# A change to a kernel

A Trainium2 kernel in Tile for eight cores. Each change is traced through the code before it is run; then its result is given, and at the end why.

## The inputs

From the reference program:

~~~python
kernel_name = 'mk_xattn_seq_d2_seqx_r4_f786ad'
~~~

The reference program's inputs, by name, type and shape, before any split over the cores:

~~~text
x: bfloat16 [16, 112, 256]
ctx_768: bfloat16 [16, 375, 192]
L0_xattn_Wq1: bfloat16 [256, 1024]
L0_xattn_Wk1: bfloat16 [256, 1024]
L0_xattn_Wv1: bfloat16 [256, 1024]
L0_xattn_Wo1: bfloat16 [1024, 256]
L0_xattn_bo1: bfloat16 [256]
L0_xattn_Wq2: bfloat16 [256, 1024]
L0_xattn_Wk2: bfloat16 [192, 1024]
L0_xattn_Wv2: bfloat16 [192, 1024]
L0_xattn_Wo2: bfloat16 [1024, 256]
L0_xattn_bo2: bfloat16 [256]
L0_xattn_Wp: bfloat16 [256, 2048]
L0_xattn_bp: bfloat16 [2048]
L0_xattn_Wf: bfloat16 [1024, 256]
L0_xattn_bf: bfloat16 [256]
L0_xattn_g1: bfloat16 [256]
L0_xattn_b1: bfloat16 [256]
L0_xattn_g2: bfloat16 [256]
L0_xattn_b2: bfloat16 [256]
L0_xattn_g3: bfloat16 [256]
L0_xattn_b3: bfloat16 [256]
L1_xattn_Wq: bfloat16 [256, 256]
L1_xattn_bq: bfloat16 [256]
L1_xattn_Wk: bfloat16 [192, 256]
L1_xattn_bk: bfloat16 [256]
L1_xattn_Wv: bfloat16 [192, 256]
L1_xattn_bv: bfloat16 [256]
L1_xattn_Wo: bfloat16 [256, 256]
L1_xattn_bo: bfloat16 [256]
L1_xattn_ln_g: bfloat16 [256]
L1_xattn_ln_b: bfloat16 [256]
L1_xattn_W1: bfloat16 [256, 1024]
L1_xattn_b1: bfloat16 [1024]
L1_xattn_W2: bfloat16 [1024, 256]
L1_xattn_b2: bfloat16 [256]
~~~

## The kernel

This version passes the check below.

~~~python
import contextlib
from concourse import bass, mybir
from concourse.masks import make_identity
BF = mybir.dt.bfloat16
F32 = mybir.dt.float32
I32 = mybir.dt.int32
AF = mybir.ActivationFunctionType
OP = mybir.AluOpType
ACT = mybir.EngineType.Activation
POOL = mybir.EngineType.Pool
DVE = mybir.EngineType.DVE
PE = mybir.EngineType.PE
PSUM = bass.MemoryType.PSUM
NB = 2
T = 112
KT = 125
NH = 16
EPS = 1e-5
LO, HI = 1e-25, 1e25
def input_shard_spec():
    ax = ("core_a", "core_b", "hbm")
    return {"x": (ax, None, None), "ctx_768": (ax, None, None)}
def weave(*lists):
    items = []
    for n, l in enumerate(lists):
        for i, f in enumerate(l):
            items.append(((i + 0.5) / len(l), n, i, f))
    for it in sorted(items, key=lambda t: t[:3]):
        it[3]()
def run(*fs):
    for f in fs:
        if isinstance(f, (list, tuple)):
            run(*f)
        else:
            f()
def kernel(tc, ins, outs):
    nc = tc.nc
    out = outs[0]
    W = lambda l, n: ins["L%d_xattn_%s" % (l, n)]
    with contextlib.ExitStack() as es:
        wp = es.enter_context(tc.sbuf_pool(name="w", bufs=1))
        kp = es.enter_context(tc.sbuf_pool(name="work", bufs=2))
        psS = es.enter_context(tc.tile_pool(name="psS", bufs=2, space=PSUM))
        psV = es.enter_context(tc.tile_pool(name="psV", bufs=2, space=PSUM))
        psM = es.enter_context(tc.tile_pool(name="psM", bufs=2, space=PSUM))
        x_bf = wp.tile([T, NB, 256], BF, name="x_bf")
        nc.sync.dma_start(out=x_bf[:], in_=ins["x"].rearrange("b t f -> t b f"))
        ctx = wp.tile([KT, NB, 3, 192], BF, name="ctx")
        nc.sync.dma_start(out=ctx[:], in_=ins["ctx_768"].rearrange("b (k p) f -> p b k f", p=KT))
        rowsA = wp.tile([8, 128], BF, name="rowsA")
        for i, n in enumerate(("g1", "b1", "g2", "b2")):
            nc.sync.dma_start(out=rowsA[2 * i:2 * i + 2, :], in_=W(0, n).rearrange("(c p) -> c p", p=128))
        def loadw(l, n):
            w = W(l, n)
            kk, m = w.shape
            if kk == 192:
                t = wp.tile([128, 2, m], BF, name="w%d%s" % (l, n))
                for f in range(2):
                    nc.sync.dma_start(out=t[:, f, :], in_=w[64 * f:64 * f + 128, :])
                return t
            t = wp.tile([128, kk // 128, m], BF, name="w%d%s" % (l, n))
            nc.sync.dma_start(out=t[:], in_=w.rearrange("(k p) m -> p k m", p=128))
            return t
        wk2 = loadw(0, "Wk2")
        wq1 = loadw(0, "Wq1")
        wk1 = loadw(0, "Wk1")
        wv1 = loadw(0, "Wv1")
        wv2 = loadw(0, "Wv2")
        wo1 = loadw(0, "Wo1")
        wq2 = loadw(0, "Wq2")
        wo2 = loadw(0, "Wo2")
        lwk = loadw(1, "Wk")
        lwv = loadw(1, "Wv")
        wpp = loadw(0, "Wp")
        wf = loadw(0, "Wf")
        lwq = loadw(1, "Wq")
        lwo = loadw(1, "Wo")
        lw1 = loadw(1, "W1")
        lw2 = loadw(1, "W2")
        mhalf = wp.tile([128, 2], F32, name="mhalf")
        nc.vector.memset(mhalf[:], -0.5)
        warm = wp.tile([128, 2], F32, name="warm")
        nc.scalar.activation(warm[:], mhalf[:], AF.Exp)
        ident = wp.tile([128, 128], BF, name="ident")
        make_identity(nc, ident[:])
        mask = wp.tile([128, 2, T], BF, name="mask")
        iot = wp.tile([128, 1], I32, name="iot")
        nc.gpsimd.iota(iot[:], pattern=[[0, 1]], base=0, channel_multiplier=1)
        def make_mask():
            modd_i = wp.tile([128, 1], I32, name="modd_i")
            nc.vector.tensor_scalar(modd_i[:], iot[:], 4, 1, OP.logical_shift_right, OP.bitwise_and)
            modd = wp.tile([128, 1], F32, name="modd")
            nc.vector.tensor_copy(modd[:], modd_i[:])
            nc.vector.memset(mask[:], 1.0)
            nc.vector.tensor_scalar(mask[:, 1, :], mask[:, 1, :], modd[:], None, OP.mult)
            nc.vector.tensor_tensor(out=mask[:, 0, :], in0=mask[:, 0, :], in1=mask[:, 1, :], op=OP.subtract)
        later = [("bp", 0, 16), ("bq", 1, 2), ("bk", 1, 2), ("b1", 1, 8), ("g3", 0, 2), ("b3", 0, 2),
                 ("ln_g", 1, 2), ("ln_b", 1, 2), ("bv", 1, 2)]
        rows = wp.tile([128, 128], BF, name="rows")
        zer = wp.tile([128, 512], BF, name="zer")
        nc.vector.memset(zer[:].bitcast(F32), 0.0)
        nc.vector.memset(rows[:].bitcast(F32), 0.0)
        col = {("g1", 0): 0, ("b1", 0): 2, ("g2", 0): 4, ("b2", 0): 6}
        r = 0
        for n, l, c in later:
            col[(n, l)] = 8 + r
            r += c
        def load_rows():
            for n, l, c in later:
                r = col[(n, l)] - 8
                nc.gpsimd.dma_start(out=rows[r:r + c, :], in_=W(l, n).rearrange("(c p) -> c p", p=128))
        nrow = r
        vcol = wp.tile([128, 8 + nrow], F32, name="vcol")
        def vc(n, l, i):
            c = col[(n, l)] + i
            return vcol[:, c:c + 1]
        def vcolA():
            pt = psM.tile([128, 8], BF, name="mm")
            nc.tensor.transpose(pt[:], rowsA[:], ident[:8, :8])
            nc.vector.tensor_copy(vcol[:, 0:8], pt[:])
        def vcolB():
            pt = psM.tile([128, 128], BF, name="mm")
            nc.tensor.transpose(pt[:], rows[:], ident[:])
            nc.vector.tensor_copy(vcol[:, 8:8 + nrow], pt[:, 0:nrow])
        def bias_mm(ps, n, l, i, cnt, cols, start):
            c = col[(n, l)] + i - 8
            nc.tensor.matmul(ps, rows[:], ident[:, c:c + cnt].unsqueeze(2).broadcast_to([128, cnt, cols]), start=start, stop=False, skip_group_check=True)
        ctxT = wp.tile([128, 2, NB, 384], BF, name="ctxT")
        nc.vector.memset(ctxT[0:64, 1, :, :].rearrange("p b s -> p (b s)").bitcast(F32), 0.0)
        nc.vector.memset(ctxT[:, 0, :, 375:384], 0.0)
        nc.vector.memset(ctxT[64:128, 1, :, 375:384], 0.0)
        k1 = [wp.tile([128, 8, 128], BF, name="k1_%d" % b) for b in range(NB)]
        PB = [wp.tile([128, 3, NH, 128], BF, name="P%d" % b) for b in range(NB)]
        Vs1 = [wp.tile([T, NH, 65], BF, name="Vs1_%d" % b) for b in range(NB)]
        Vs2 = wp.tile([KT, NB, 3, NH, 65], BF, name="Vs2")
        Vs3 = wp.tile([KT, NB, 3, NH, 17], BF, name="Vs3")
        for b in range(NB):
            nc.vector.memset(k1[b][:, :, T:128], 0.0)
            nc.vector.memset(Vs1[b][:, :, 64:65], 1.0)
        for b in range(NB):
            nc.vector.memset(PB[b][:, 0, :, T:128], 0.0)
        for b in range(NB):
            nc.vector.memset(PB[b][:, 1:3, :, T:128].rearrange("p a b c -> p (a b) c"), 0.0)
        nc.vector.memset(Vs2[:, :, :, :, 64:65].rearrange("p a k b c -> p (a k b) c"), 1.0)
        nc.vector.memset(Vs3[:, :, :, :, 16:17].rearrange("p a k b c -> p (a k b) c"), 1.0)
        bc = {}
        def bcasts():
            for l, n in ((0, "bo1"), (0, "bo2"), (0, "bf"), (1, "bo"), (1, "b2")):
                t = wp.tile([T, 256], BF, name="bc%d%s" % (l, n))
                nc.gpsimd.dma_start(out=t[:], in_=W(l, n)[:].unsqueeze(0).broadcast_to([T, 256]))
                bc[(l, n)] = t
        def evac(o, i, eng):
            if eng == "v":
                nc.vector.tensor_copy(o, i)
            else:
                nc.scalar.copy(o, i)
        def ctx_T(b, f):
            pa = psM.tile([128, 3, 128], BF, name="mm")
            for k in range(3):
                nc.tensor.transpose(pa[:, k, :KT], ctx[:, b, k, f * 64:f * 64 + 128], ident[:KT, :KT])
            lo = 64 * f
            evac(ctxT[lo:, f, b, 0:375].rearrange("p (k t) -> p k t", k=3), pa[lo:, :, :KT], "av"[f])
        K2 = wp.tile([128, 8, NB, 384], BF, name="K2")
        K3 = wp.tile([128, 2, NB, 384], BF, name="K3")
        def k_proj2(m, eng):
            ps = psS.tile([128, 2, 512], F32, name="s")
            for f in range(2):
                for b in range(NB):
                    nc.tensor.matmul(ps[:, b, 0:384], wk2[:, f, m * 128:(m + 1) * 128], ctxT[:, f, b, :], start=(f == 0), stop=(f == 1))
            evac(K2[:, m, :, :], ps[:, :, 0:384], eng)
        def k_half2(b, m):
            ps = psM.tile([128, 384], F32, name="mm")
            for f in range(2):
                nc.tensor.matmul(ps[:], wk2[:, f, m * 128:(m + 1) * 128], ctxT[:, f, b, :], start=(f == 0), stop=(f == 1))
            evac(K2[:, m, b, :], ps[:], "v")
        def k_proj3(b, m):
            ps = psM.tile([128, 384], F32, name="mm")
            bias_mm(ps[:].unsqueeze(1), "bk", 1, m, 1, 384, True)
            for f in range(2):
                nc.tensor.matmul(ps[:], lwk[:, f, m * 128:(m + 1) * 128], ctxT[:, f, b, :], start=False, stop=(f == 1), skip_group_check=True)
            evac(K3[:, m, b, :], ps[:], "av"[b])
        def v_half2(b, k, n):
            ps = psM.tile([128, 512], F32, name="mm")
            for f in range(2):
                nc.tensor.matmul(ps[:], ctxT[:, f, b, k * KT:k * KT + 128], wv2[:, f, n * 512:(n + 1) * 512], start=(f == 0), stop=(f == 1))
            evac(Vs2[:, b, k, n * 8:n * 8 + 8, 0:64], ps[:KT, :].rearrange("p (h d) -> p h d", h=8), "v")
        def v_proj2(b, k, eng):
            ps = psS.tile([128, 2, 512], F32, name="s")
            for f in range(2):
                for n in range(2):
                    nc.tensor.matmul(ps[:, n, :], ctxT[:, f, b, k * KT:k * KT + 128], wv2[:, f, n * 512:(n + 1) * 512], start=(f == 0), stop=(f == 1))
            evac(Vs2[:, b, k, :, 0:64], ps[:KT, :, :].rearrange("p n (h d) -> p (n h) d", h=8), eng)
        def v_proj3(b, k, eng):
            ps = psV.tile([128, 256], F32, name="pv")
            for f in range(2):
                nc.tensor.matmul(ps[:], ctxT[:, f, b, k * KT:k * KT + 128], lwv[:, f, :], start=(f == 0), stop=(f == 1))
            evac(Vs3[:, b, k, :, 0:16], ps[:KT, :].rearrange("p (h d) -> p h d", h=NH), eng)
        rdens = wp.tile([T, 3, NB, NH], F32, name="rdens")
        fin = [wp.tile([T, 256], BF, name="fin%d" % b) for b in range(NB)]
        every = [wp.tile([T, 8, 256], BF, name="every%d" % b) for b in range(NB)]
        ones = wp.tile([T, 128], BF, name="ones")
        nc.vector.memset(ones[:], 1.0)
        cnt_i = wp.tile([1, 1], I32, name="cnt_i")
        NR = 3 * NB * NH
        ok = wp.tile([T, NR], BF, name="ok")
        okn = wp.tile([T, NH + 1], BF, name="okn")
        okb = wp.tile([T, 1], BF, name="okb")
        def in_range(dst, c0, c1):
            rd = rdens[:].rearrange("p l b h -> p (l b h)")[:, c0:c1]
            nc.vector.tensor_scalar(dst, rd, LO, None, OP.is_ge)
            nc.vector.scalar_tensor_tensor(dst, rd, HI, dst, OP.is_le, OP.mult)
        def check_dens0():
            in_range(ok[:, 0:NR - NH], 0, NR - NH)
            with nc.allow_low_precision("counts up to 96 are exact in bf16"):
                nc.vector.tensor_reduce(out=okn[:, NH:NH + 1], in_=ok[:, 0:NR - NH], op=OP.add, axis=mybir.AxisListType.X)
        def check_dens():
            in_range(okn[:, 0:NH], NR - NH, NR)
            with nc.allow_low_precision("counts up to 96 are exact in bf16"):
                nc.vector.tensor_reduce(out=okb[:], in_=okn[:], op=OP.add, axis=mybir.AxisListType.X)
            pc = psV.tile([128, 1], F32, name="pv")
            nc.tensor.matmul(pc[:], ones[:], okb[:], start=True, stop=True)
            nc.vector.tensor_copy(cnt_i[:], pc[0:1, :])
        def chain(b, kp, bt, guard=False):
            S = {}
            st = {}
            def ln_stat(src):
                s6 = kp.tile([T, 6], F32, name="st" + bt)
                mv = kp.tile([T, 2], F32, name="mv" + bt)
                rs = kp.tile([T, 1], F32, name="rs" + bt)
                nc.vector.bn_stats(s6[:], src)
                nc.vector.bn_aggr(mv[:], s6[:])
                nc.vector.tensor_scalar_add(mv[:, 1:2], mv[:, 1:2], EPS)
                nc.gpsimd.tensor_tensor(out=rs[:], in0=mv[:, 1:2], in1=mhalf[:T, 0:1], op=OP.pow)
                st["ln"] = (src, mv, rs)
            def ln_norm():
                src, mv, rs = st["ln"]
                st["xn"] = kp.tile([T, 256], BF, name="xn" + bt)
                nc.vector.tensor_scalar(st["xn"][:], src, mv[:, 0:1], rs[:], OP.subtract, OP.mult)
            def transp(xn, g=None, bb=None):
                pt = psM.tile([128, 2, T], BF, name="mm")
                dst = kp.tile([128, 2, T], BF, name="xT" + bt)
                for k in range(2):
                    nc.tensor.transpose(pt[:, k, :], xn[:, k * 128:(k + 1) * 128], ident[:T, :T])
                if g is None:
                    evac(dst[:], pt[:], "v")
                else:
                    for k in range(2):
                        nc.vector.tensor_scalar(dst[:, k, :], pt[:, k, :], vc(g[0], g[1], k), vc(bb[0], bb[1], k), OP.mult, OP.add)
                return dst
            def o_proj(OT, w, nk, res, dst):
                ps = psM.tile([T, 256], F32, name="mm")
                for k in range(nk):
                    st["mm"] = nc.tensor.matmul(ps[:], OT[:, k, :], w[:, k, :], start=(k == 0), stop=(k == nk - 1))
                nc.vector.tensor_tensor(out=dst, in0=ps[:], in1=res, op=OP.add)
                return ps
            def resb(src, bias, tag):
                t = kp.tile([T, 256], F32, name="rb" + tag + bt, bufs=1)
                nc.gpsimd.tensor_tensor(out=t[:], in0=src, in1=bias[:], op=OP.add)
                return t
            P = PB[b]
            def proj_step(w, dst, m, eng):
                def f():
                    ps = psM.tile([128, 4, T], F32, name="mm")
                    xT = st["xT"]
                    for j in range(4):
                        for k in range(2):
                            nc.tensor.matmul(ps[:, j, :], w[:, k, (m + j) * 128:(m + j + 1) * 128], xT[:, k, :], start=(k == 0), stop=(k == 1))
                    evac(dst()[:, m:m + 4, 0:T], ps[:], eng)
                return f
            def row_max(heads):
                mx = kp.tile([T, NH], F32, name="mx" + bt)
                for grp in heads:
                    ps = psS.tile([128, 2, 512], F32, name="s")
                    for h, j, l, r, pos in grp:
                        kw = {"tile_position": pos} if pos else {}
                        n = r.shape[1]
                        nc.tensor.matmul(ps[:T, j, 0:n], l, r, start=True, stop=True, **kw)
                    for h, j, l, r, pos in grp:
                        nc.vector.tensor_reduce(out=mx[:, h:h + 1], in_=ps[:T, j, 0:r.shape[1]], op=OP.max, axis=mybir.AxisListType.X)
                mneg = kp.tile([T, 128], BF, name="mneg" + bt)
                nc.vector.memset(mneg[:], 0.0)
                nc.vector.tensor_scalar(mneg[:, 0:NH], mx[:], -1.0, None, OP.mult)
                pt = psM.tile([128, T], BF, name="mm")
                nc.tensor.transpose(pt[:], mneg[:], ident[:T, :T])
                mT = kp.tile([128, T], BF, name="mT" + bt)
                nc.vector.tensor_copy(mT[:], pt[:])
                st["mT"] = mT
            def sub_max(o, h, stop):
                nc.tensor.matmul(o, ident[:, h:h + 1].broadcast_to([128, 128]), st["mT"][:], start=False, stop=stop, skip_group_check=True)
            def max64(kslice, nk, kt_n):
                def f():
                    kf = lambda m: K2[:, m, b, 0:KT * 3] if kt_n == 3 else k1[b][:, m, 0:T]
                    row_max([[(2 * m + j, j, st["q"][j * 64:(j + 1) * 64, m, :], kf(m)[j * 64:(j + 1) * 64, :], None) for j in range(2)]
                             for m in range(8)])
                return f
            def exp_steps(kslice, nk, kt_n):
                def step(k, hf):
                    def f():
                        qT = st["q"]
                        ps = psS.tile([128, 2, 512], F32, name="s")
                        for i in range(4):
                            m = hf * 4 + i
                            for j in range(2):
                                st["mm"] = nc.tensor.matmul(ps[:, j, i * T:(i + 1) * T], kslice(m, k)[j * 64:(j + 1) * 64, :],
                                                 qT[j * 64:(j + 1) * 64, m, :], start=(i == 0), stop=(i == 3 and not guard), skip_group_check=True)
                        if guard:
                            for i in range(4):
                                for j in range(2):
                                    sub_max(ps[:, j, i * T:(i + 1) * T], 2 * (hf * 4 + i) + j, i == 3)
                        nc.scalar.activation(P[:nk, k, hf * 8:hf * 8 + 8, 0:T].rearrange("p (j i) q -> p j i q", j=2),
                                             ps[:nk, :, 0:4 * T].rearrange("p j (i q) -> p j i q", i=4), AF.Exp, scale=0.125)
                    return f
                return ([max64(kslice, nk, kt_n)] if guard else []) + [step(k, hf) for hf in range(2) for k in range(kt_n)]
            def pv_steps(li, nk, kt_n, V, engs):
                def mm(g):
                    def f():
                        if g == 0:
                            st["OT"] = kp.tile([128, 8, T], BF, name="OT" + bt, bufs=1)
                        pv = psV.tile([128, 4, 65], F32, name="pv")
                        for i in range(4):
                            m, j = 2 * g + i // 2, i % 2
                            slot = (m // 4) * 8 + j * 4 + m % 4
                            for k in range(kt_n):
                                nc.tensor.matmul(pv[:, i, :], P[:nk, k, slot, :], V(k, 2 * m + j), start=(k == 0), stop=(k == kt_n - 1))
                        rc = rdens[:, li, b, g * 4:g * 4 + 4]
                        nc.vector.reciprocal(rc, pv[:T, :, 64])
                        O = kp.tile([T, 4, 64], BF, name="O" + bt)
                        nc.vector.tensor_tensor(out=O[:], in0=pv[:T, :, 0:64], in1=rc.unsqueeze(2).broadcast_to([T, 4, 64]), op=OP.mult)
                        st["O%d" % g] = O
                    return f
                def tr(g):
                    def f():
                        O = st["O%d" % g]
                        pt = psM.tile([128, 2, T], BF, name="mm")
                        for i in range(2):
                            nc.tensor.transpose(pt[:, i, :], O[:, 2 * i:2 * i + 2, :].rearrange("p a d -> p (a d)"), ident[:T, :T])
                        evac(st["OT"][:, g * 2:g * 2 + 2, :], pt[:], engs[g])
                    return f
                return [mm(0), mm(1), tr(0), mm(2), tr(1), mm(3), tr(2), tr(3)]
            def ln1():
                ln_stat(x_bf[:, b, :])
                ln_norm()
            def xt1():
                st["xT"] = transp(st["xn"], ("g1", 0), ("b1", 0))
                st["q"] = kp.tile([128, 8, T], BF, name="q" + bt)
            def v1(n):
                def f():
                    ps = psM.tile([T, 512], F32, name="mm")
                    for k in range(2):
                        nc.tensor.matmul(ps[:], st["xT"][:, k, :], wv1[:, k, n * 512:(n + 1) * 512], start=(k == 0), stop=(k == 1))
                    evac(Vs1[b][:, n * 8:n * 8 + 8, 0:64], ps[:].rearrange("p (h d) -> p h d", h=8), "av"[n])
                return f
            S["ln1"] = [ln1]
            S["xt1"] = [xt1]
            S["qk1"] = [proj_step(wq1, lambda: st["q"], 0, "a"), proj_step(wq1, lambda: st["q"], 4, "v"),
                        proj_step(wk1, lambda: k1[b], 0, "a"), proj_step(wk1, lambda: k1[b], 4, "v")]
            S["v1"] = [v1(0), v1(1)]
            S["exp1"] = exp_steps(lambda m, k: k1[b][:, m, :], T, 1)
            S["pv1"] = pv_steps(0, T, 1, lambda k, h: Vs1[b][:, h, :], "avav")
            def wo_1():
                st["rb"] = resb(x_bf[:, b, :], bc[(0, "bo1")], "1")
                st["x1"] = kp.tile([T, 256], F32, name="x1" + bt, bufs=1)
                o_proj(st["OT"], wo1, 8, st["rb"][:], st["x1"][:])
                ln_stat(st["x1"][:])
            def ln2():
                st["rb"] = resb(st["x1"][:], bc[(0, "bo2")], "2")
                st["xT"] = transp(st["xn"], ("g2", 0), ("b2", 0))
                st["q"] = kp.tile([128, 8, T], BF, name="q" + bt)
            S["wo1"] = [wo_1, ln_norm, ln2]
            S["q2"] = [proj_step(wq2, lambda: st["q"], 0, "a"), proj_step(wq2, lambda: st["q"], 4, "v")]
            S["exp2"] = exp_steps(lambda m, k: K2[:, m, b, k * KT:k * KT + 128], KT, 3)
            S["pv2"] = pv_steps(1, KT, 3, lambda k, h: Vs2[:, b, k, h, :], "vvvv")
            def wo_2():
                st["x2"] = kp.tile([T, 256], F32, name="x2" + bt, bufs=1)
                o_proj(st["OT"], wo2, 8, st["rb"][:], st["x2"][:])
                ln_stat(st["x2"][:])
            def ln3():
                st["rb"] = resb(st["x2"][:], bc[(0, "bf")], "3")
                st["xT"] = transp(st["xn"], ("g3", 0), ("b3", 0))
                st["hT"] = kp.tile([128, 8, T], BF, name="hT" + bt, bufs=1)
            S["wo2"] = [wo_2, ln_norm, ln3]
            def glu(m):
                def f():
                    ps = psS.tile([128, 2, 512], F32, name="s")
                    xT = st["xT"]
                    for j in (1, 0):
                        o = ps[:, j, 0:4 * T].rearrange("p (i t) -> p i t", i=4)
                        bias_mm(o, "bp", 0, 8 * j + m, 4, T, True)
                        for i in range(4):
                            c = (m + i + 8 * j) * 128
                            for k in range(2):
                                st["mm"] = nc.tensor.matmul(o[:, i, :], wpp[:, k, c:c + 128], xT[:, k, :], start=False, stop=(k == 1 and i == 3), skip_group_check=True)
                    gt = kp.tile([128, 4 * T], BF, name="gt" + bt)
                    nc.scalar.activation(gt[:], ps[:, 1, 0:4 * T], AF.Gelu)
                    nc.vector.tensor_tensor(out=st["hT"][:, m:m + 4, :].rearrange("p i t -> p (i t)"), in0=ps[:, 0, 0:4 * T], in1=gt[:], op=OP.mult)
                return f
            S["glu"] = [glu(0), glu(4)]
            def wff():
                st["x3"] = kp.tile([T, 256], F32, name="x3" + bt, bufs=1)
                st["xn"] = kp.tile([T, 256], BF, name="xn" + bt)
                st["ps3"] = o_proj(st["hT"], wf, 8, st["rb"][:], st["xn"][:])
            def xt3():
                ps = st["ps3"]
                st["xT"] = transp(st["xn"])
            def x3f():
                ps = st["ps3"]
                nc.vector.tensor_tensor(out=st["x3"][:], in0=ps[:], in1=st["rb"][:], op=OP.add)
            def rb4():
                rb = resb(st["x3"][:], bc[(1, "b2")], "4")
                nc.gpsimd.tensor_tensor(out=rb[:], in0=rb[:], in1=bc[(1, "bo")][:], op=OP.add)
                st["rb"] = rb
            def q3():
                qab = kp.tile([128, 2, 2, T], BF, name="qab" + bt, bufs=1)
                ps = psM.tile([128, 2, T], F32, name="mm")
                for m in range(2):
                    for k in range(2):
                        nc.tensor.matmul(ps[:, m, :], lwq[:, k, m * 128:(m + 1) * 128], st["xT"][:, k, :], start=(k == 0), stop=(k == 1))
                for m in range(2):
                    nc.vector.scalar_tensor_tensor(qab[:, m, :, :], ps[:, m, :].unsqueeze(1).broadcast_to([128, 2, T]), vc("bq", 1, m), mask[:], OP.add, OP.mult)
                st["qab"] = qab
            S["wf"] = [wff, xt3, q3, x3f]
            S["rb4"] = [rb4]
            def exp3(k, u):
                def f():
                    ps = psS.tile([128, 2, 512], F32, name="s")
                    for m in range(2):
                        for j in range(2):
                            r = 2 * u + j
                            st["mm"] = nc.tensor.matmul(ps[:, j, m * 224:(m + 1) * 224], K3[32 * r:32 * r + 32, m, b, k * KT:k * KT + 128],
                                             st["qab"][32 * r:32 * r + 32, m, :, :].rearrange("p a t -> p (a t)"),
                                             start=(m == 0), stop=(m == 1 and not guard), skip_group_check=True, tile_position=(32 * r, 0))
                    if guard:
                        for m in range(2):
                            for a in range(2):
                                for j in range(2):
                                    sub_max(ps[:, j, m * 224 + a * T:m * 224 + (a + 1) * T], m * 8 + (2 * u + j) * 2 + a, m == 1 and a == 1)
                    nc.scalar.activation(P[:KT, k, u * 8:u * 8 + 8, 0:T].rearrange("p (j i) q -> p j i q", j=2),
                                         ps[:KT, :, 0:4 * T].rearrange("p j (i q) -> p j i q", i=4), AF.Exp, scale=0.25)
                return f
            def max3():
                row_max([[(m * 8 + r * 2 + a, r % 2, st["qab"][32 * r:32 * r + 32, m, a, :], K3[32 * r:32 * r + 32, m, b, 0:KT * 3], (32 * r, 0))
                          for r in (2 * u, 2 * u + 1)] for m in range(2) for u in range(2) for a in range(2)])
            S["exp3"] = ([max3] if guard else []) + [exp3(k, u) for u in range(2) for k in range(3)]
            def pv3(u):
                def f():
                    if u == 0:
                        st["pv"] = psV.tile([128, NH, 17], F32, name="pv")
                    for h in range(NH):
                        m, rr = divmod(h, 8)
                        r, a = divmod(rr, 2)
                        if r // 2 != u:
                            continue
                        slot = r * 4 + m * 2 + a
                        for k in range(3):
                            nc.tensor.matmul(st["pv"][:, h, :], P[:KT, k, slot, :], Vs3[:, b, k, h, :], start=(k == 0), stop=(k == 2))
                return f
            def nrm3():
                pv = st["pv"]
                rc = rdens[:, 2, b, :]
                nc.vector.reciprocal(rc, pv[:T, :, 16])
                O = kp.tile([T, NH, 16], BF, name="O3" + bt, bufs=1)
                nc.vector.tensor_tensor(out=O[:], in0=pv[:T, :, 0:16], in1=rc.unsqueeze(2).broadcast_to([T, NH, 16]), op=OP.mult)
                pt = psM.tile([128, 2, T], BF, name="mm")
                OT = kp.tile([128, 2, T], BF, name="OT3" + bt, bufs=1)
                for k in range(2):
                    st["mm"] = nc.tensor.transpose(pt[:, k, :], O[:].rearrange("p h d -> p (h d)")[:, k * 128:(k + 1) * 128], ident[:T, :T])
                for k in range(2):
                    nc.vector.tensor_scalar(OT[:, k, :], pt[:, k, :], vc("bv", 1, k), None, OP.add)
                st["OT3"] = OT
            def wo_3():
                o4 = kp.tile([T, 256], F32, name="o4" + bt, bufs=1)
                o_proj(st["OT3"], lwo, 2, bc[(1, "bo")][:], o4[:])
                ln_stat(o4[:])
            def ln4():
                st["xT"] = transp(st["xn"], ("ln_g", 1), ("ln_b", 1))
            S["pv3"] = [pv3(0), pv3(1), nrm3, wo_3, ln_norm, ln4]
            def ffn(h, half):
                def f():
                    if half == 0:
                        st["psf"] = psS.tile([128, 2, 512], F32, name="s")
                    if h == 0 and half == 0:
                        st["g4"] = kp.tile([128, 8, T], BF, name="g4" + bt, bufs=1)
                    ps = st["psf"][:, 0, 0:4 * T].rearrange("p (i t) -> p i t", i=4)
                    if half == 0:
                        bias_mm(ps, "b1", 1, 4 * h, 4, T, True)
                    for i in (2 * half, 2 * half + 1):
                        c = (4 * h + i) * 128
                        for k in range(2):
                            nc.tensor.matmul(ps[:, i, :], lw1[:, k, c:c + 128], st["xT"][:, k, :], start=False, stop=(k == 1 and i == 3), skip_group_check=True)
                    if half == 1:
                        nc.scalar.activation(st["g4"][:, 4 * h:4 * h + 4, :], ps, AF.Gelu)
                return f
            def out_o():
                st["po"] = psV.tile([T, 256], F32, name="pv")
                for k in range(2):
                    nc.tensor.matmul(st["po"][:], st["OT3"][:, k, :], lwo[:, k, :], start=(k == 0), stop=False)
            def out4(h):
                def f():
                    po = st["po"]
                    for k in range(4 * h, 4 * h + 4):
                        nc.tensor.matmul(po[:], st["g4"][:, k, :], lw2[:, k, :], start=False, stop=(k == 7))
                return f
            def out_add():
                nc.vector.tensor_tensor(out=fin[b][:], in0=st["po"][:], in1=st["rb"][:], op=OP.add)
            S["ffn"] = [ffn(0, 0), ffn(0, 1), ffn(1, 0), ffn(1, 1), out_o, out4(0), out4(1), out_add]
            S["st"] = st
            return S
        def after(ch):
            return tc.issue_after(ch["st"]["mm"].ins)
        A, B = chain(0, kp, "0"), chain(1, kp, "1")
        es2 = contextlib.ExitStack()
        es2.enter_context(tc.manual_schedule(engines={ACT, POOL}))
        pw = psS.tile([128, 2, 512], F32, name="s")
        for i in range(8):
            nc.tensor.matmul(pw[:, i % 2, :], zer[:, 0:128], zer[:], start=True, stop=True)
        run(A["ln1"], B["ln1"], vcolA, A["xt1"], B["xt1"], make_mask, load_rows, bcasts)
        run([lambda b=b, f=f: ctx_T(b, f) for b in range(NB) for f in range(2)])
        kk = [lambda m=m: k_proj2(m, "av"[m % 2]) for m in range(8)]
        vv = [lambda b=b, k=k: v_proj2(b, k, "a") for b in range(NB) for k in range(3)]
        k3 = [lambda b=b, m=m: k_proj3(b, m) for b in range(NB) for m in range(2)]
        v3 = [lambda b=b, k=k: v_proj3(b, k, "v") for b in range(NB) for k in range(3)]
        run(kk[0:4])
        weave(A["qk1"] + A["v1"], B["qk1"] + B["v1"], kk[4:6])
        run(A["exp1"])
        weave(B["exp1"], A["pv1"], kk[6:8])
        run(A["wo1"][0], vv[0])
        weave(B["pv1"], vv[1:3])
        run(A["wo1"][1:3], A["q2"], vv[3], B["wo1"][0], vv[4], A["exp2"][0], B["wo1"][1:3], vv[5], vcolB)
        weave(A["exp2"][1:], B["q2"])
        weave(A["pv2"], B["exp2"])
        with tc.manual_schedule(engines={DVE}):
            run(A["wo2"][0], B["pv2"][0:2], A["wo2"][1], B["pv2"][2:4], A["wo2"][2], B["pv2"][4:8], A["glu"][0], B["wo2"][0], A["glu"][1])
            with after(A):
                run(k3[0:2])
            run(B["wo2"][1], A["wf"][0], B["wo2"][2], A["wf"][3], A["wf"][1:3], B["glu"][0], B["glu"][1])
        run(A["exp3"][0])
        with after(A):
            run(v3[0:2])
        run(B["wf"][0], B["wf"][3], A["exp3"][1])
        with after(A):
            run(v3[2], k3[2])
        run(B["wf"][1], A["exp3"][2])
        with after(A):
            run(k3[3])
        run(B["wf"][2], A["rb4"], B["rb4"], A["exp3"][3])
        with after(A):
            run(v3[3:4])
        run(A["exp3"][4])
        with after(A):
            run(v3[4:5])
        run(A["exp3"][5])
        with after(A):
            run(v3[5:6])
        with tc.manual_schedule(engines={PE}):
            run(B["exp3"][0], A["pv3"][0], B["exp3"][1], A["pv3"][1], B["exp3"][2], B["exp3"][3], A["pv3"][2], B["exp3"][4], A["pv3"][3], B["pv3"][0],
                B["exp3"][5], A["pv3"][4], B["pv3"][1], A["pv3"][5], check_dens0, B["pv3"][2], A["ffn"][0], check_dens, B["pv3"][3], A["ffn"][1:6],
                B["pv3"][4:6], A["ffn"][6:8], B["ffn"][0:7])
        es2.close()
        good = nc.values_load(cnt_i[0:1, 0:1], min_val=0, max_val=T * 3 * NB * NH)
        def redo(b):
            with tc.If(good < T * 3 * NB * NH, preferred_fallthrough_block=False):
                with tc.sbuf_pool(name="redo%d" % b, bufs=1) as gp:
                    G = chain(b, gp, "g", True)
                    for n in ("ln1", "xt1", "qk1", "v1", "exp1", "pv1", "wo1", "q2", "exp2", "pv2", "wo2", "glu", "wf", "exp3", "rb4", "pv3", "ffn"):
                        run(G[n])
        redo(0)
        run(B["ffn"][7])
        redo(1)
        with tc.collective(replica_groups=[list(range(8))], shared_outs=[e[:] for e in every], sems=NB) as cc:
            inc = [cc.remote_dma_broadcast_einops(every[b][:], fin[b][:], remote_sem=cc.sems[b], repeat="R p f -> S p R f") for b in range(NB)]
            for b in range(NB):
                cc.wait_inc(cc.sems[b], inc[b], acquire=[every[b][:]])
        for b in range(NB):
            nc.sync.dma_start(out=out.rearrange("(r b) t f -> b t r f", b=NB)[b], in_=every[b][:])
~~~

## The check

Each version is built for the chip and then run in the instruction-level simulator with its race detector on. The run must end, and the outputs must be finite and agree with the reference within bounds. A version can fail by a data race, a semaphore race, a deadlock, NaN or inf, wrong values, a read of memory that it has not written, or a refusal by the build. The simulator fills memory that was never written with NaN and refuses most reads of bytes that still belong to an earlier tile. Tile gives a tile its slot at its first write; tiles of one tag take their slots in the order in which the code first writes them, while other ready work may be reordered; a deadlock over slots is found when the kernel is built.

## Change 1, to the kernel above

~~~diff
--- before.py
+++ after.py
@@ -563,6 +563,8 @@
                     G = chain(b, gp, "g", True)
                     for n in ("ln1", "xt1", "qk1", "v1", "exp1", "pv1", "wo1", "q2", "exp2", "pv2", "wo2", "glu", "wf", "exp3", "rb4", "pv3", "ffn"):
                         run(G[n])
+                    if b == 0:
+                        nc.vector.tensor_copy(B["st"]["rb"][0:1, 0:1], B["st"]["rb"][0:1, 0:1])
         redo(0)
         run(B["ffn"][7])
         redo(1)
~~~

### Trace

1. The diff has one hunk. After the `for n in (...): run(G[n])` loop in `redo(b)`, still inside `tc.If` and the `gp` pool, it adds for `b == 0` an in-place `nc.vector.tensor_copy` on `B["st"]["rb"][0:1, 0:1]`. This touches one fp32 element, at partition 0 and column 0, of an SBUF tile. No pool, tag, PSUM bank, explicit semaphore or loop bound changes.

2. Which tile is `B["st"]["rb"]` at that moment? `chain` ends with `S["st"] = st`, so the lookup reaches B's dictionary. Before `redo(0)` the assignments to `st["rb"]` for B run in this order: `wo_1` ("rb11"), `ln2` ("rb21"), `ln3` ("rb31"), `rb4` ("rb41"). `B["rb4"]` runs in the line `run(B["wf"][2], A["rb4"], B["rb4"], ...)`, before `es2.close()`. The guarded chain G has its own `st` and never rebinds B's entry. The tile is therefore "rb41", [112, 256] F32, and the name exists when the line is traced.

3. Are its bytes written, and does the tile still own them? `resb` writes all of [T, 256] with `nc.gpsimd.tensor_tensor(out=t[:], ...)`, and `rb4` adds `bc[(1, "bo")]` in place over the same range. No other `resb` call for chain "1" uses tag "4", and the guarded chain uses "rb4g" in `gp`. The tile's last reader is `out_add`, run as `B["ffn"][7]` after `redo(0)`: `in1=st["rb"][:]`. Its release must follow that access, so the slot has not been recycled when the copy runs. The copied element is finite data.

4. Is the operand legal? Source and destination are SBUF, both F32 and 4-byte aligned, starting at partition 0, with shape [1, 1]. VectorE supports the copy. The Trainium skill warns that partially overlapping operands come out wrong when the two-port mode splits the stream in halves. Here there is one element and source equals destination, so no second half exists to be overwritten early. The stored value equals the value read.

5. What orders the copy? Writers before it: two Pool instructions. Reader after it: `out_add` on DVE. The Trainium skill states that VectorE's drain does not make a same-engine read-after-write safe without a semaphore. No `tile_critical` surrounds these instructions, so Tile tracks Pool-to-DVE and DVE-to-DVE accesses and emits the waits. Its in-block neighbour before the copy is G's `out_add`, writing `fin[0]` from `po` and "rb4g"; it shares no bytes with "rb41".

6. Can the untaken branch strand a wait? If `good` equals 112·96 = 10752, the block is skipped, and `out_add` must not wait for an increment that never comes. The block already writes outer tiles whose later readers lie outside: G's `out_add` writes `fin[0]`, read by the broadcast, and `redo(0)` writes `rdens` slices and `PB[0]`. The new write is the same sort of dependency: the If is scheduled as one discrete unit, with its semaphores generated by Tile for both paths.

7. The new edge pins `B["ffn"][7]` behind the If. Does that create a slot cycle? `B["ffn"][0:7]` has written B's `po` in psV, which has `bufs=2`, so one slot stays held during `redo(0)`. G's demand on the other slot: `pv_steps` mm(0) takes it, and its reciprocal and multiply read it; then mm(1) takes it, on to mm(3), for both uses of `pv_steps`. In `pv3` one `pv` tile serves u=0 and u=1 and is finished by `nrm3`; then `out_o` takes `po`. At each point one psV slot suffices, since no two G tiles of this tag must be live together. Slots come from the free pool, so the held one is simply left out.

8. The other PSUM tags: B's last psS tile, `psf`, was read by its Gelu in `ffn(1,1)`, before the If. B's last psM tile is consumed in `transp` of `ln4`. Both are free for G. `B["ffn"][7]` needs only `po` and "rb41" and produces nothing that G reads, so no return edge from `out_add` into the block exists. No cycle forms.

9. Values: on a skipped branch nothing changes; on a taken one, the element is rewritten with itself. `fin[1]` is identical either way. `redo(1)` skips the copy because `b == 1`.

10. Weighing: the riskiest access is the conditional DVE write of "rb41" ahead of `out_add`. It is covered by Tile's tracked dependency, with the later `in1=st["rb"][:]` keeping the tile alive. The remaining doubt is builder handling of this conditional edge. The forecast is a pass.

Verdict before the run: it passes the check (chance of passing: 85 in 100).

### Result

The version deadlocked.

~~~text
concourse.bass_interp.DeadlockException: Deadlock detected!
Tile pv_1731 (needed by I-1578, BassTileConditionalBlock from kernel.py::561) is waiting for a slot of tag 'pv' (without tag= or offset=, a tile's tag is its name) of pool 'psV' (bufs=2); only 1 of that tag's slots is held (by pv_1551), but this control-flow block can't start until as many are free as its body uses.
If the tiles on a line above must be live at the same time, raise bufs= for their tag or give some of them another tag.
Core 0, ins I-2416, InstTensorTensor from kernel.py::504 deadlocked waiting for instruction I-2414, InstTensorCopy from kernel.py::567 to complete in instruction I-2416
Core 0, ins I-2417, BassTileConditionalBlock from kernel.py::561 deadlocked waiting for instruction I-2415, BassTilePoolBoundary (release boundary of pool redo0) from kernel.py::562 to complete in instruction I-2417
Core 0, ins I-2417, BassTileConditionalBlock from kernel.py::561 deadlocked waiting for instruction I-2416, InstTensorTensor from kernel.py::504 to complete in instruction I-2417
Core 0, ins I-2417, BassTileConditionalBlock from kernel.py::561 deadlocked waiting for instruction I-2058, InstTensorTensor from kernel.py::328 to start in instruction I-2417
Core 0, ins I-2417, BassTileConditionalBlock from kernel.py::561 deadlocked waiting for instruction I-2165, InstTensorTensor from kernel.py::407 to start in instruction I-2417
Core 0, ins I-2417, BassTileConditionalBlock from kernel.py::561 deadlocked waiting for instruction I-1819, InstTensorCopy from kernel.py::156 to start in instruction I-2417
Core 0, ins I-2417, BassTileConditionalBlock from kernel.py::561 deadlocked waiting for instruction I-2077, InstTensorTensor from kernel.py::254 to start in instruction I-2417
Core 0, ins I-2417, BassTileConditionalBlock from kernel.py::561 deadlocked waiting for instruction I-2357, InstTensorScalarPtr from kernel.py::468 to start in instruction I-2417
[cut]
~~~

## Trying a fix

Block I-1578 (line 561, the If of `redo(0)`) needs psV tile pv_1731. The message says it starts only when as many slots are free as its body uses; its body can use both of psV's two. The one holder, pv_1551, is B's `po` from `out_o`. Its last reader is `out_add`, I-2416 (line 504), which now waits for the added copy, I-2414 (line 567), inside that block: a circle. Before the change nothing tied `out_add` to the block, so it could release `po` first. A repair can free `po` before the block. A third slot does not fit: psS takes 4 banks, psV 2, psM 2, all 8. Copying `po` into B's `x3`, whose last read is in `rb4`, needs no space and leaves `out_add` behind the added copy.

~~~diff
--- before.py
+++ after.py
@@ -566,4 +566,6 @@
                     if b == 0:
                         nc.vector.tensor_copy(B["st"]["rb"][0:1, 0:1], B["st"]["rb"][0:1, 0:1])
+        nc.vector.tensor_copy(B["st"]["x3"][:], B["st"]["po"][:])
+        B["st"]["po"] = B["st"]["x3"]
         redo(0)
         run(B["ffn"][7])
~~~

The copy becomes the last access to B's PSUM `po`, so both psV slots can be free when the block starts. `out_add` then adds two fp32 SBUF tiles of [112, 256], with unchanged values. The new write to `x3` waits for its Pool reader in `rb4`; no later tile asks for that slot. The small risk left is a further wait hidden by this deadlock, at the reader after the conditional write. A pass is likely. Chance of passing: 91 in 100.

The patched version passed the check.

The pass confirms that giving up B's PSUM slot before `redo(0)` removes the deadlock, with the added copy still ahead of `out_add`; the patched version was not run on a chip. For the check this cures the fault and keeps the whole change. It costs one more DVE copy of [112, 256]. Moving `run(B["ffn"][7])` before `redo(0)` would also free the slot, but would lose the order of the copy before the add.

## Why change 1 failed

The rule is the message's own, for a tag whose held slots belong to tiles that the block does not use, like `pv` here: the control-flow block starts only when as many of that tag's slots are free as its body uses, so slots are counted at block entry. A slot that the block needs and that is released only by work waiting on that block closes a circle.

In the passing kernel the block wrote nothing that B's `out_add` read. Although printed after `redo(0)`, `out_add` could be scheduled before the block and free the slot.

On a chip. The build stops while the instructions are being ordered, so no program exists and nothing reaches a chip.

The trace in hindsight. Step 7 went wrong. It asked the right question, with the right new edge and the right held tile, then closed it with "At each point one psV slot suffices" and "Slots come from the free pool, so the held one is simply left out". That assumed that an `If` can start with only as many free slots as the lifetimes of its tiles need. Step 6 had already written that the If is "scheduled as one discrete unit", and step 7 did not carry this over to slots.

The guarded chain traces ten `pv` tiles: four in each of two `pv_steps`, one in `pv3`, one in `out_o`. With `bufs=2` the unit asks for both slots while `po` keeps one.

Step 8's "No cycle forms" falls with it: it looked only for a data edge from `out_add` back into the block and missed the slot release, which is a return edge too. Steps 2 to 5 hold, and so does what step 8 says of `psS` and `psM`. In step 6 only `fin[0]` is an example of an outer tile with a later reader outside: nothing after `redo(0)` reads the `rdens` slices or `PB[0]` that it writes.

To carry over. When a change makes an instruction after a Tile `If` depend on a write inside it, list the pool slots which that instruction must release, and compare them with all slots of those tags that the block's body uses, counted at block entry rather than tile by tile.
